# DLRM tower with two pairwise-interaction layers and a three-layer top network

A Trainium2 kernel in raw Bass, and a series of changes to it. Each change is traced through the code, then its result is given.

GpSimd gathers embedding rows, and the body walks 32 chunks of four embedding columns, two per loop turn. For chunk c + 1, VectorE multiplies field pairs and the tensor engine multiplies the products by `w0` into `cur_bank`, while chunk c's second layer runs in `act_bank` and `dve_bank`. ScalarE and VectorE weight those banks with `x0` into `parts`, and GpSimd folds `parts` in a three-level tree into `left`. Numbered slots fix where each engine issues its step within a chunk, and semaphores with per-chunk counts order the engines. After the loop the sums pass through the dense layers to the output.

## The inputs

The reference program's inputs, by name, type and shape:

~~~text
dense_ctx: float32 [512, 16]
ids: int32 [512, 32]
tbl_0: float32 [125000, 32]
tbl_1: float32 [1250, 32]
tbl_2: float32 [12500, 32]
tbl_3: float32 [12500, 32]
tbl_4: float32 [12500, 32]
tbl_5: float32 [12500, 32]
tbl_6: float32 [1250, 32]
tbl_7: float32 [1250, 32]
tbl_8: float32 [125000, 32]
tbl_9: float32 [1000, 32]
tbl_10: float32 [1250, 32]
tbl_11: float32 [1250, 32]
tbl_12: float32 [1000, 32]
tbl_13: float32 [125000, 32]
tbl_14: float32 [125000, 32]
tbl_15: float32 [125000, 32]
tbl_16: float32 [1250, 32]
tbl_17: float32 [1250, 32]
tbl_18: float32 [125000, 32]
tbl_19: float32 [125000, 32]
tbl_20: float32 [1250, 32]
tbl_21: float32 [12500, 32]
tbl_22: float32 [1000, 32]
tbl_23: float32 [12500, 32]
tbl_24: float32 [12500, 32]
tbl_25: float32 [1250, 32]
tbl_26: float32 [1000, 32]
tbl_27: float32 [1000, 32]
tbl_28: float32 [1000, 32]
tbl_29: float32 [1250, 32]
tbl_30: float32 [1000, 32]
tbl_31: float32 [1000, 32]
W_top1: float32 [272, 512]
b_top1: float32 [512]
W_top2: float32 [512, 256]
b_top2: float32 [256]
W_top3: float32 [256, 1]
L0_rec_filter_0: float32 [1, 1024, 128]
L0_rec_filter_1: float32 [1, 4096, 128]
~~~

## The kernel

This version passes the check below.

~~~python
from contextlib import ExitStack
import concourse.bass as bass
from concourse import mybir
FP32 = mybir.dt.float32
FP32R = mybir.dt.float32r
INT32 = mybir.dt.int32
ALU = mybir.AluOpType
ACT = mybir.ActivationFunctionType
B, F, D = 512, 32, 32
N1 = N2 = 128
DENSE, H1, H2 = 16, 512, 256
P = 128
BLOCKS = B // P
DC = 4
COLS = DC * P
CPB = D // DC
CHUNKS = BLOCKS * CPB
HG = COLS // N2
GROUPS = F // HG
EACH = GROUPS // 2
SHIFTS = F // 2
COPIES = P // F
UNROLL = 2
CPAIRS = DC // 2
TREE = 3
LEFTS = 2
STEPS = 5
DVE_PAIR = {0: (1,), 4: (2, 3), 8: (0,), 12: (4,)}
PAIR_ORDER = [step for steps in DVE_PAIR.values() for step in steps]
ACT_HIGH16, DVE_LOW16 = 9, 12
PE_PRODUCT = {17: 1, 18: 2, 20: 3, 22: 0, 23: 4}
PRODUCT_ORDER = list(PE_PRODUCT.values())
FIRST_PAIRS = [1, 0, 2, 3, 4]
FIRST_ORDER = [1, 2, 3, 4, 0]
ACT_HIGH, DVE_LOW, DVE_SUM = 25, 28, 0
ACT_X0 = 21
ACT_X4 = 29
ACT_TURN, PE_TURN, ACT_TURNED = 1, 6, 8
ACT_LEFT, DVE_TOTAL, DVE_FOLD = 20, 24, 28
DVE_Z1_HALF, DVE_Z1, DVE_Z2, PE_Z2, ACT_Z2 = 8, 12, 16, 22, 25
LAST_TABLES = 6
WARM_UP = 16
def dlrm_tower(nc, ids, tables, w0_ab, w0_ba, w0_half, w1, w_top1, b_top1, w_top2, b_top2, w_top3, dense_t,
               identity, parity, x0_dram, out):
    ctx = ExitStack()
    with ctx:
        def sb(name, shape, dt=FP32):
            return ctx.enter_context(nc.sbuf_tensor(name, shape, dt))
        def sem(name):
            return ctx.enter_context(nc.semaphore(name))
        ident = sb("ident", [P, P])
        ids_sb = sb("ids_sb", [P, BLOCKS, F], INT32)
        ids_next = sb("ids_next", [P, F], INT32)
        rows_next = sb("rows_next", [P, F, D])
        rows = sb("rows", [P, BLOCKS, F, D])
        x0 = [sb(f"x0_{i}", [P, F, DC]) for i in range(2)]
        turn_in = sb("turn_in", [P, DC * F])
        turned = sb("turned", [P, P])
        x4 = [sb(f"x4_{i}", [P, COLS]) for i in range(2)]
        shifts = [sb(f"shifts_{i}", [P, STEPS, COLS]) for i in range(2)]
        pair = [sb(f"pair_{i}", [P, COLS]) for i in range(STEPS - 1)]
        pair16_hl = sb("pair16_hl", [P, COLS], FP32R)
        w0_sb = sb("w0_sb", [P, STEPS - 1, N1])
        w0_t = sb("w0_t", [P, STEPS - 1, N1])
        w0_half_sb = sb("w0_half_sb", [P, N1])
        w0_half_r = sb("w0_half_r", [P, N1], FP32R)
        w0_half_hl = sb("w0_half_hl", [P, N1], FP32R)
        parity_sb = sb("parity_sb", [P, 2])
        w1_sb = sb("w1_sb", [P, F, N2])
        w1_high = sb("w1_high", [P, F * N2], FP32R)
        w1_low = sb("w1_low", [P, F * N2], FP32R)
        cur_high = [sb(f"cur_high_{i}", [P, COLS], FP32R) for i in range(2)]
        cur_low = [sb(f"cur_low_{i}", [P, COLS], FP32R) for i in range(2)]
        sum1 = sb("sum1", [P, BLOCKS, DC, P])
        acc = sb("acc", [P, 4, 2, N2])
        parts = [[sb(f"parts_{i}{j}", [P, EACH * HG * N2]) for j in range(2)] for i in range(2)]
        half = sb("half", [P, 1024 + 512])
        sum2 = sb("sum2", [P, BLOCKS, DC, N2])
        wt1 = sb("wt1", [P, 2, H1])
        wt1_dense = sb("wt1_dense", [DENSE, H1])
        wt2 = sb("wt2", [P, H1 // P, H2])
        wt3 = sb("wt3", [P, H2 // P])
        bt1 = sb("bt1", [P, H1 // P])
        bt2 = sb("bt2", [P, H2 // P])
        dense_sb = sb("dense_sb", [DENSE, B])
        z1 = sb("z1", [P, B])
        free = w1_sb[:].rearrange("p h n -> p (h n)")
        a1 = free[:, 0:H1 // P * B].rearrange("p (k b) -> p k b", b=B)
        a2 = free[:, H1 // P * B:(H1 + H2) // P * B].rearrange("p (k b) -> p k b", b=B)
        z1_half = free[:, (H1 + H2) // P * B:][:, 0:BLOCKS * 2 * P].rearrange("p (k h b) -> p k h b", k=BLOCKS, h=2)
        lefts = free[:, 0:LEFTS * DC * 2 * N2].rearrange("p (i t l n) -> p i t l n", i=LEFTS, t=DC, l=2)
        left = [lefts[:, i, :, :, :] for i in range(LEFTS)]
        z2, y_sb = pair[1], pair[0][0:1, 0:B]
        z2_half = free[:, H1 // P * B:(H1 + H2) // P * B].rearrange("p (k t n) -> p k t n", k=BLOCKS, t=2)
        z2_rows = rows_next[:].rearrange("p f d -> p (f d)")[:, 0:BLOCKS * N2].rearrange("p (k n) -> p k n", n=N2)
        first_x0 = parts[0][0][:, 0:DC * (F + SHIFTS)].rearrange("p (d f) -> p d f", d=DC)
        last_total = parts[0][0][:, 0:DC * N2]
        first_wide = [parts[1][i // 4][:, i % 4 * COLS:(i % 4 + 1) * COLS] for i in range(1 + STEPS)]
        def first_fields(step):
            first_field, field_step = (0, 0) if step < 0 else (SHIFTS, 0) if step == 0 else ((step - 1) * COPIES, 1)
            src = first_x0[:, 0, first_field:]
            return bass.AP(src.tensor, src.offset,
                           [[EACH * HG * N2, P], [F + SHIFTS, DC], [1, F], [field_step, COPIES]])
        def spread_out(step):
            return first_wide[1 + step].rearrange("p (d f i) -> p d f i", d=DC, f=F)
        bank = [ctx.enter_context(nc.psum_tensor(f"bank{i}", [P, COLS], FP32)) for i in range(8)]
        dve_bank, act_bank, cur_bank, x4_bank = bank[0:4], bank[4:6], bank[6], bank[7]
        turn_bank = cur_bank
        first_bank, warm_bank = [bank[5]] + dve_bank + [bank[4]], bank[7]
        def pair16_bank(chunk):
            if isinstance(chunk, int) and chunk == 0:
                return first_bank[FIRST_PAIRS.index(0) + 1]
            return cur_bank
        a1_bank, a2_bank, y_bank = [bank[4], bank[5], bank[7], dve_bank[0]], dve_bank[1:3], dve_bank[3]
        ids_in = sem("ids_in")
        w1_in = sem("w1_in")
        w0_in = sem("w0_in")
        top_in = sem("top_in")
        zeroed = sem("zeroed")
        w1_high_done = sem("w1_high_done")
        w1_low_done = sem("w1_low_done")
        w0_done = sem("w0_done")
        w0_half_high = sem("w0_half_high")
        first_fields_ready = sem("first_fields_ready")
        dve_wide = sem("dve_wide")
        act_wide = sem("act_wide")
        first_turned = sem("first_turned")
        x4_copied = sem("x4_copied")
        first_gathered = [sem("first_gathered"), sem("last_gathered")]
        gathered = sem("gathered")
        ids_moved = sem("ids_moved")
        rows_ready = sem("rows_ready")
        x0_ready = sem("x0_ready")
        turn_ready = sem("turn_ready")
        transposed = sem("transposed")
        turned_ready = sem("turned_ready")
        written = sem("written")
        loaded = sem("loaded")
        x4_loaded = sem("x4_loaded")
        x4_ready = sem("x4_ready")
        paired = sem("paired")
        high16 = sem("high16")
        low16 = sem("low16")
        multiplied = sem("multiplied")
        cur_high_ready = sem("cur_high_ready")
        cur_low_ready = sem("cur_low_ready")
        summed = sem("summed")
        for_dve = sem("for_dve")
        for_act = sem("for_act")
        mac = sem("mac")
        act_prod = sem("act_prod")
        tree = sem("tree")
        left_copied = sem("left_copied")
        left_free = sem("left_free")
        folded = sem("folded")
        last_tree = sem("last_tree")
        z1_step = sem("z1_step")
        z2_step = sem("z2_step")
        z2_turned = sem("z2_turned")
        z2_ready = sem("z2_ready")
        top_product = sem("top_product")
        top_relu = sem("top_relu")
        y_ready = sem("y_ready")
        y_out = sem("y_out")
        block = ctx.enter_context(nc.Block())
        MACS = HG * EACH
        PAIRS = CHUNKS * CPAIRS
        WRITES, LOADS = 2, STEPS
        def wait(eng, semaphore, value):
            if not isinstance(value, int) or value > 0:
                eng.wait_ge(semaphore, value)
        def block_of(chunk):
            if isinstance(chunk, int):
                return chunk // CPB
            return (chunk >> (CPB.bit_length() - 1)).with_bounds(min_val=0, max_val=BLOCKS - 1)
        def in_block(chunk):
            if isinstance(chunk, int):
                return chunk % CPB
            return (chunk & (CPB - 1)).with_bounds(min_val=0, max_val=CPB - 1)
        def products_before(chunk, step):
            if isinstance(chunk, int) and chunk < 2:
                return (chunk - 1) * STEPS + STEPS
            return (chunk - 1) * STEPS + PRODUCT_ORDER.index(step) + 1
        def paired_at(chunk, step):
            order = FIRST_PAIRS if isinstance(chunk, int) and chunk == 0 else PAIR_ORDER
            return chunk * STEPS + order.index(step) + 1
        def body_loop(eng, body):
            body(0, True, False)
            with eng.Fori(1, CHUNKS // UNROLL - 1) as turn:
                body(turn * UNROLL, False, False)
            body(CHUNKS - UNROLL, False, True)
        @block.sync
        def _(sp):
            sp.dma_start(ids_sb[:], ids.rearrange("(k p) f -> p k f", p=P)).then_inc(ids_in, 16)
            sp.dma_start(ident[:], identity).then_inc(w0_in, 16)
            sp.dma_start(w0_sb[:], w0_ab).then_inc(w0_in, 16)
            sp.dma_start(w0_t[:], w0_ba).then_inc(w0_in, 16)
            sp.dma_start(w0_half_sb[:], w0_half).then_inc(w0_in, 16)
            sp.dma_start(parity_sb[:], parity).then_inc(w0_in, 16)
            sp.dma_start(w1_sb[:], w1.rearrange("(h m) n -> m h n", h=F)).then_inc(w1_in, 16)
            sp.dma_start(wt1[:], w_top1[0:2 * P, :].rearrange("(k p) n -> p k n", p=P)).then_inc(top_in, 16)
            sp.dma_start(wt1_dense[:], w_top1[2 * P:, :]).then_inc(top_in, 16)
            sp.dma_start(wt2[:], w_top2.rearrange("(k p) n -> p k n", p=P)).then_inc(top_in, 16)
            sp.dma_start(wt3[:], w_top3).then_inc(top_in, 16)
            sp.dma_start(bt1[:], b_top1).then_inc(top_in, 16)
            sp.dma_start(bt2[:], b_top2).then_inc(top_in, 16)
            sp.dma_start(dense_sb[:], dense_t).then_inc(top_in, 16)
            def shift_through_dram(c, u):
                sp.wait_ge(turned_ready, c)
                to = x0_dram[u]
                for first_field, fields in ((0, F), (F, SHIFTS)):
                    if first_field > 0:
                        wait(sp, paired, (c - 1) * STEPS)
                    sp.dma_start(to[first_field:first_field + fields, :].rearrange("f (d b) -> (f d) b", d=DC),
                                 turned[0:fields * DC, :]).then_inc(written, 16)
                sp.wait_ge(written, c * (WRITES * 16))
                def load(dst, first_field, field_step, done):
                    src = bass.AP(to.tensor, to.offset + first_field * COLS,
                                  [[COLS, F], [field_step * COLS, COPIES], [1, COLS]])
                    sp.dma_start(dst, src).then_inc(done, 16)
                load(x4[u][:], 0, 0, x4_loaded)
                wait(sp, loaded, (c - 1) * (LOADS * 16))
                load(shifts[u][:, 0, :], SHIFTS, 0, loaded)
                for step in range(1, STEPS):
                    load(shifts[u][:, step, :], (step - 1) * COPIES, 1, loaded)
            shift_through_dram(1, 1)
            def body(first_chunk, first, last):
                for u in range(UNROLL):
                    if not last:
                        shift_through_dram(first_chunk + u + 2, u)
            body_loop(sp, body)
            sp.wait_ge(y_ready, 1)
            sp.dma_start(out.rearrange("b o -> o b"), y_sb).then_inc(y_out, 16)
            sp.wait_ge(y_out, 16)
        @block.gpsimd
        def _(pool):
            pool.wait_ge(ids_in, 16)
            for f in range(F):
                nc.gpsimd.indirect_dma_start(
                    out=rows[:, 0, f, :], out_offset=None, in_=tables[f],
                    in_offset=bass.IndirectOffsetOnAxis(ids_sb[:, 0, f:f + 1], 0)).then_inc(
                        first_gathered[f >= F - LAST_TABLES], 16)
            def sum_parts(chunk, pair_no, t):
                tile = pair_no * 2 + t % 2
                src, width, at = parts[t // 2 % 2][t % 2], EACH * HG * N2 // 2, 0
                if t % 2 == 0:
                    pool.wait_ge(act_prod, (pair_no + 1) * (2 * EACH))
                    pool.wait_ge(mac, (pair_no + 1) * (2 * MACS))
                for level in range(TREE):
                    if level > 0:
                        pool.wait_ge(tree, tile * TREE + level)
                    if level == TREE - 1:
                        dst = left[t // DC % LEFTS][:, t % DC, :, :].rearrange("p l n -> p (l n)")
                        if t % DC == 0:
                            pool.wait_ge(left_free, chunk + 1)
                    else:
                        dst = half[:, at:at + width]
                    nc.gpsimd.tensor_tensor(dst, src[:, 0:width], src[:, width:2 * width],
                                            ALU.add).then_inc(tree, 1)
                    src, at, width = dst, at + width, width // 2
            tiles = CPB * DC
            rows_at = tiles - 2 * DC - 7
            EARLY = F * (tiles - 1 - rows_at) // tiles
            late = {t: [] for t in range(tiles)}
            for f in range(EARLY, F):
                late[(f - EARLY) * (rows_at - 1) // (F - EARLY)].append(f)
            for f in range(EARLY):
                late[rows_at + 1 + f * (tiles - 1 - rows_at) // EARLY].append(f)
            def gather(f):
                nc.gpsimd.indirect_dma_start(
                    out=rows_next[:, f, :], out_offset=None, in_=tables[f],
                    in_offset=bass.IndirectOffsetOnAxis(ids_next[:, f:f + 1], 0)).then_inc(gathered, 16)
            def fetch_ids(k):
                nc.gpsimd.tensor_copy(ids_next[:], ids_sb[:, bass.ds(k, 1), :].rearrange(
                    "p o f -> p (o f)")).then_inc(ids_moved, 1)
                pool.wait_ge(ids_moved, k)
            def block_body(k, next_block, one_after):
                for t in range(tiles if next_block else tiles - 1):
                    sum_parts(k * CPB + t // DC, k * (tiles // 2) + t // 2, t)
                    if next_block and t == rows_at:
                        pool.wait_ge(gathered, (k + 1) * (F * 16))
                        nc.gpsimd.tensor_copy(
                            rows[:, bass.ds(k + 1, 1), :, :].rearrange("p o f d -> p (o f d)"),
                            rows_next[:].rearrange("p f d -> p (f d)")).then_inc(rows_ready, 1)
                        if one_after:
                            fetch_ids(k + 2)
                            pool.wait_ge(rows_ready, k + 2)
                    if (next_block and t < rows_at) or (one_after and t > rows_at):
                        for f in late[t]:
                            gather(f)
            pool.wait_ge(first_gathered[0], (F - LAST_TABLES) * 16)
            pool.wait_ge(first_gathered[1], LAST_TABLES * 16)
            nc.gpsimd.memset(half[:, 0:1], 0.0).then_inc(rows_ready, 1)
            fetch_ids(1)
            for f in range(EARLY):
                gather(f)
            with pool.Fori(0, BLOCKS - 2) as k:
                block_body(k, True, True)
            block_body(BLOCKS - 2, True, False)
            block_body(BLOCKS - 1, False, False)
        def rows_of(c):
            return rows[:, bass.ds(block_of(c), 1), :, bass.ds(in_block(c) * DC, DC)].rearrange("p o f d -> p (o f) d")
        def act_x0_waits(act, c):
            wait(act, act_prod, (c - 1) * (2 * EACH * CPAIRS))
            wait(act, mac, (c - 1) * (2 * MACS * CPAIRS))
        def act_x0(act, c, u):
            nc.scalar.copy(x0[u][:], rows_of(c)).then_inc(x0_ready, 1)
        def act_turn_waits(act, c):
            act.wait_ge(rows_ready, block_of(c) + 1)
            wait(act, transposed, c - 1)
        def act_turn(act, c):
            nc.scalar.copy(turn_in[:].rearrange("p (f d) -> p f d", d=DC), rows_of(c)).then_inc(turn_ready, 1)
        def act_turned(act, c):
            act.wait_ge(transposed, c)
            wait(act, written, (c - 1) * (WRITES * 16))
            nc.scalar.copy(turned[:], turn_bank[:, 0:P]).then_inc(turned_ready, 1)
        def act_x4(act, c, u):
            act.wait_ge(x4_loaded, c * 16)
            act.wait_ge(paired, c * STEPS)
            wait(act, folded, c - 2)
            nc.scalar.copy(x4_bank[:], x4[u][:]).then_inc(x4_ready, 1)
        def act_left(act, c, u, pairs_before):
            act.wait_ge(tree, (c + 1) * (DC * TREE))
            act.wait_ge(paired, pairs_before)
            nc.scalar.copy(x4_bank[:].rearrange("p (t n) -> p t n", t=DC),
                           left[u][:, :, 0, :]).then_inc(left_copied, 1)
        def act_high16(act, c):
            act.wait_ge(paired, paired_at(c, 0))
            wait(act, multiplied, products_before(c, 0))
            nc.scalar.copy(pair16_hl[:], pair16_bank(c)[:]).then_inc(high16, 1)
        def act_high(act, c, u):
            act.wait_ge(multiplied, (c + 1) * STEPS)
            wait(act, for_dve, (c - 1) * (2 * EACH * CPAIRS))
            nc.scalar.activation(cur_high[u][:], cur_bank[:], ACT.Relu).then_inc(cur_high_ready, 1)
        def act_spread(step):
            nc.scalar.copy(spread_out(step), first_fields(step)).then_inc(act_wide, 1)
        @block.scalar
        def _(act):
            act.wait_ge(w0_in, 5 * 16)
            nc.scalar.copy(w0_half_r[:], w0_half_sb[:]).then_inc(w0_half_high, 1)
            act.wait_ge(w1_in, 16)
            nc.scalar.copy(w1_high[:], w1_sb[:].rearrange("m h n -> m (h n)")).then_inc(w1_high_done, 1)
            act_turn_waits(act, 1)
            act_turn(act, 1)
            act.wait_ge(first_fields_ready, 3)
            act_spread(2)
            act.wait_ge(first_turned, 1)
            nc.scalar.copy(x4[0][:], first_bank[0][:]).then_inc(x4_copied, 1)
            act_spread(3)
            act_spread(4)
            act_turned(act, 1)
            act_x0(act, 0, 0)
            act_high16(act, 0)
            act_high(act, 0, 0)
            act_x4(act, 1, 1)
            def body(first_chunk, first, last):
                for u in range(UNROLL):
                    c = first_chunk + u
                    for q in range(CPAIRS):
                        pair_no = c * CPAIRS + q
                        if q == 0:
                            act.wait_ge(x0_ready, c + 1)
                        for e in range(EACH):
                            for ab in range(2):
                                slot = q * 2 * GROUPS + 4 * e + ab
                                if slot == ACT_X0 and not (last and u == UNROLL - 1):
                                    act_x0_waits(act, c + 1)
                                if slot == ACT_TURN and not last:
                                    act_turn_waits(act, c + 2)
                                if e == 0:
                                    wait(act, tree, (pair_no - 2) * (2 * TREE) + ab * TREE + 1)
                                act.wait_ge(for_act, (pair_no * EACH + e) * 2 + ab + 1)
                                for i in range(HG):
                                    h, at = 2 * e * HG + i, (e * HG + i) * N2
                                    ins = nc.scalar.activation(
                                        parts[q][ab][:, at:at + N2], act_bank[ab][:, i * N2:(i + 1) * N2],
                                        ACT.Copy, scale=x0[u][:, h, 2 * q + ab:2 * q + ab + 1])
                                ins.then_inc(act_prod, 1)
                                if slot == ACT_X0 and not (last and u == UNROLL - 1):
                                    act_x0(act, c + 1, 1 - u)
                                if slot == ACT_HIGH16 and not (last and u == UNROLL - 1):
                                    act_high16(act, c + 1)
                                if slot == ACT_HIGH and not (last and u == UNROLL - 1):
                                    act_high(act, c + 1, 1 - u)
                                if slot == ACT_TURN and not last:
                                    act_turn(act, c + 2)
                                if slot == ACT_LEFT and not (first and u == 0):
                                    act_left(act, c - 1, 1 - u,
                                             CHUNKS * STEPS if last and u == UNROLL - 1 else (c + 2) * STEPS)
                                if slot == ACT_X4 and not last:
                                    act_x4(act, c + 2, u)
                                if slot == ACT_TURNED and not last:
                                    act_turned(act, c + 2)
                                if slot == ACT_Z2 and last and u == UNROLL - 1:
                                    act.wait_ge(z2_turned, 1)
                                    nc.scalar.copy(z2[:, 0:B - P], turn_bank[:, 0:B - P]).then_inc(z2_ready, 1)
            body_loop(act, body)
            act.wait_ge(z2_turned, 2)
            nc.scalar.copy(z2[:, B - P:], turn_bank[:, B - P:]).then_inc(z2_ready, 1)
            act.wait_ge(top_in, 7 * 16)
            for i in range(H1 // P):
                act.wait_ge(top_product, i + 1)
                nc.scalar.activation(a1[:, i, :], a1_bank[i][:], ACT.Relu,
                                     bias=bt1[:, i:i + 1]).then_inc(top_relu, 1)
            for i in range(H2 // P):
                act.wait_ge(top_product, H1 // P + i + 1)
                nc.scalar.activation(a2[:, i, :], a2_bank[i][:], ACT.Relu,
                                     bias=bt2[:, i:i + 1]).then_inc(top_relu, 1)
            act.wait_ge(top_product, H1 // P + H2 // P + 1)
            nc.scalar.copy(y_sb, y_bank[0:1, :]).then_inc(y_ready, 1)
        def dve_pair(dve, c, u, step, turn=True):
            fields, shifted = x4_bank[:], shifts[u][:, step, :]
            if isinstance(c, int) and c == 0:
                i = FIRST_PAIRS.index(step) + 1
                dve.wait_ge(first_turned, 1 + i)
                dve.wait_ge(x4_copied, 1)
                fields, shifted = first_bank[i][:], x4[u][:]
            else:
                dve.wait_ge(loaded, c * (LOADS * 16))
                dve.wait_ge(x4_ready, c)
            if step == 0:
                dst = pair16_bank(c)
                if dst is cur_bank:
                    wait(dve, summed, c)
                    if turn:
                        dve.wait_ge(turned_ready, c + 1)
            else:
                wait(dve, multiplied, products_before(c, step))
                dst = pair[step - 1]
            nc.vector.tensor_tensor(dst[:], fields, shifted, ALU.mult).then_inc(paired, 1)
        def dve_low16(dve, c):
            dve.wait_ge(high16, c + 1)
            nc.vector.tensor_tensor(pair16_hl[P // 2:, :], pair16_bank(c)[P // 2:, :], pair16_hl[P // 2:, :].bitcast(FP32),
                                    ALU.subtract).then_inc(low16, 1)
        def dve_low(dve, c, u):
            dve.wait_ge(cur_high_ready, c + 1)
            wait(dve, for_dve, (c - 1) * (2 * EACH * CPAIRS))
            nc.vector.scalar_tensor_tensor(
                out=cur_low[u][:], in0=cur_bank[:], scalar=0.0, in1=cur_high[u][:].bitcast(FP32),
                op0=ALU.max, op1=ALU.subtract).then_inc(cur_low_ready, 1)
        def dve_sum(dve, c):
            s1 = sum1[:, bass.ds(block_of(c), 1), :, :].rearrange("p o d b -> p (o d b)")
            wait(dve, summed, c)
            nc.vector.scalar_tensor_tensor(
                out=s1, in0=cur_bank[:], scalar=0.0, in1=s1, op0=ALU.max, op1=ALU.add).then_inc(summed, 1)
        def dve_z2(dve, first_block, end_block):
            dve.wait_ge(folded, end_block * CPB)
            n = slice(first_block, end_block)
            nc.vector.tensor_tensor(z2_half[:, n, :, :], sum2[:, n, 0:2, :], sum2[:, n, 2:4, :],
                                    ALU.add).then_inc(z2_step, 1)
            dve.wait_ge(z2_step, 1 if first_block == 0 else 3)
            nc.vector.tensor_tensor(z2_rows[:, n, :], z2_half[:, n, 0, :], z2_half[:, n, 1, :],
                                    ALU.add).then_inc(z2_step, 1)
        def dve_total(dve, c, u):
            dve.wait_ge(left_copied, c + 1)
            half_total = x4_bank[:].rearrange("p (t n) -> p t n", t=DC)
            nc.vector.tensor_tensor(half_total, half_total, left[u][:, :, 1, :], ALU.add).then_inc(left_free, 1)
        def dve_fold(dve, c, k, total):
            dve.wait_ge(left_free, c + LEFTS + 1)
            s2 = sum2[:, bass.ds(k, 1), :, :].rearrange("p o t n -> p (o t n)")
            nc.vector.scalar_tensor_tensor(
                out=s2, in0=total, scalar=0.0, in1=s2, op0=ALU.max, op1=ALU.add).then_inc(folded, 1)
        @block.vector
        def _(dve):
            nc.vector.memset(sum1[:], 0.0).then_inc(zeroed, 1)
            nc.vector.memset(sum2[:], 0.0).then_inc(zeroed, 1)
            nc.vector.memset(acc[:, 0, 0, 0:1], 0.0).then_inc(left_free, LEFTS)
            dve.wait_ge(w0_in, 5 * 16)
            nc.vector.tensor_tensor(w0_sb[:], w0_sb[:], w0_t[:], ALU.add).then_inc(w0_done, 1)
            dve.wait_ge(w0_half_high, 1)
            dve.wait_ge(w0_done, 1)
            nc.vector.tensor_scalar(w0_t[:, 0, :], w0_half_sb[:], parity_sb[:, 0:1], None,
                                    ALU.mult).then_inc(w0_done, 1)
            dve.wait_ge(w0_done, 2)
            nc.vector.scalar_tensor_tensor(
                out=w0_half_hl[:], in0=w0_half_r[:].bitcast(FP32), scalar=parity_sb[:, 1:2], in1=w0_t[:, 0, :],
                op0=ALU.mult, op1=ALU.add).then_inc(w0_done, 1)
            dve.wait_ge(w1_high_done, 1)
            nc.vector.tensor_tensor(w1_low[:], w1_sb[:].rearrange("m h n -> m (h n)"), w1_high[:].bitcast(FP32),
                                    ALU.subtract).then_inc(w1_low_done, 1)
            dve.wait_ge(zeroed, 2)
            def first_copy(to, first_field, end_field):
                nc.vector.tensor_copy(
                    first_x0[:, :, to:to + end_field - first_field],
                    rows[:, 0, first_field:end_field, 0:DC].rearrange("p f d -> p d f")).then_inc(first_fields_ready, 1)
            dve.wait_ge(first_gathered[0], (F - LAST_TABLES) * 16)
            first_copy(0, 0, F - LAST_TABLES)
            first_copy(F, 0, SHIFTS)
            dve.wait_ge(first_gathered[1], LAST_TABLES * 16)
            first_copy(F - LAST_TABLES, F - LAST_TABLES, F)
            dve.wait_ge(first_fields_ready, 3)
            for step in (-1, 1, 0):
                nc.vector.tensor_copy(spread_out(step), first_fields(step)).then_inc(dve_wide, 1)
            for step in FIRST_PAIRS:
                dve_pair(dve, 0, 0, step)
            dve_low16(dve, 0)
            dve_low(dve, 0, 0)
            def body(first_chunk, first, last):
                for u in range(UNROLL):
                    c = first_chunk + u
                    for q in range(CPAIRS):
                        pair_no = c * CPAIRS + q
                        for e in range(EACH):
                            slot = q * 2 * GROUPS + 4 * e
                            if slot == DVE_SUM:
                                dve_sum(dve, c)
                            if slot == DVE_TOTAL and not (first and u == 0):
                                dve_total(dve, c - 1, 1 - u)
                            if not (last and u == UNROLL - 1):
                                for step in DVE_PAIR.get(slot, ()):
                                    dve_pair(dve, c + 1, 1 - u, step, turn=not last)
                                if slot == DVE_LOW16:
                                    dve_low16(dve, c + 1)
                                if slot == DVE_LOW:
                                    dve_low(dve, c + 1, 1 - u)
                            elif slot == DVE_Z1_HALF:
                                dve.wait_ge(summed, CHUNKS)
                                nc.vector.tensor_tensor(z1_half, sum1[:, :, 0:2, :], sum1[:, :, 2:4, :],
                                                        ALU.add).then_inc(z1_step, 1)
                            elif slot == DVE_Z1:
                                dve.wait_ge(z1_step, 1)
                                nc.vector.tensor_tensor(z1[:].rearrange("p (k b) -> p k b", k=BLOCKS),
                                                        z1_half[:, :, 0, :], z1_half[:, :, 1, :],
                                                        ALU.add).then_inc(z1_step, 1)
                            elif slot == DVE_Z2:
                                dve_z2(dve, 0, BLOCKS - 1)
                            if slot == DVE_FOLD and not (first and u == 0):
                                dve_fold(dve, c - 1, block_of(c - 1), x4_bank[:])
                            dve.wait_ge(for_dve, (pair_no * EACH + e + 1) * 2)
                            for n in range(e * HG, (e + 1) * HG):
                                for ab in range(2):
                                    i, h = n % HG, (2 * e + 1) * HG + n % HG
                                    before = dst = acc[:, u * CPAIRS + q, ab, :]
                                    if n == 0:
                                        before = parts[q][ab][:, 0:N2]
                                        dve.wait_ge(act_prod, pair_no * (2 * EACH) + ab + 1)
                                    else:
                                        dve.wait_ge(mac, pair_no * (2 * MACS) + 2 * n + ab - 1)
                                    if n == MACS - 1:
                                        dst = parts[q][ab][:, 0:N2]
                                    nc.vector.scalar_tensor_tensor(
                                        out=dst, in0=dve_bank[e % 2 * 2 + ab][:, i * N2:(i + 1) * N2],
                                        scalar=x0[u][:, h, 2 * q + ab:2 * q + ab + 1], in1=before, op0=ALU.mult,
                                        op1=ALU.add).then_inc(mac, 1)
            body_loop(dve, body)
            dve.wait_ge(act_prod, PAIRS * (2 * EACH))
            src, width = parts[CPAIRS - 1][1], EACH * HG * N2 // 2
            for level in range(TREE):
                if level == 0:
                    dve.wait_ge(mac, PAIRS * (2 * MACS))
                else:
                    dve.wait_ge(last_tree, level)
                dst = src[:, 0:width]
                if level == TREE - 1:
                    dst = left[(CHUNKS - 1) % LEFTS][:, DC - 1, :, :].rearrange("p l n -> p (l n)")
                nc.vector.tensor_tensor(dst, src[:, 0:width], src[:, width:2 * width], ALU.add).then_inc(last_tree, 1)
                width //= 2
            dve.wait_ge(last_tree, TREE)
            dve.wait_ge(tree, CHUNKS * (DC * TREE) - TREE)
            last_left = left[(CHUNKS - 1) % LEFTS]
            nc.vector.tensor_tensor(last_total.rearrange("p (t n) -> p t n", t=DC), last_left[:, :, 0, :],
                                    last_left[:, :, 1, :], ALU.add).then_inc(left_free, 1)
            dve_fold(dve, CHUNKS - 1, BLOCKS - 1, last_total)
            dve_z2(dve, BLOCKS - 1, BLOCKS)
        def pe_turn(pe, c):
            pe.wait_ge(turn_ready, c)
            wait(pe, summed, c - 1)
            nc.tensor.transpose(turn_bank[:, 0:P], turn_in[:], ident[:]).then_inc(transposed, 1)
        def pe_product(pe, c, step, order=PRODUCT_ORDER, turn=True):
            if step == order[0]:
                wait(pe, summed, c)
                if turn:
                    pe.wait_ge(turned_ready, c + 1)
                if pair16_bank(c) is cur_bank:
                    pe.wait_ge(low16, c + 1)
            if step == 0:
                pe.wait_ge(low16, c + 1)
                terms = [(w0_half_hl[:], pair16_hl[:])]
            else:
                pe.wait_ge(paired, paired_at(c, step))
                terms = [(w0_sb[:, step - 1, :], pair[step - 1][:])]
            for i, (filters, products) in enumerate(terms):
                ins = nc.tensor.matmul(cur_bank[:], filters, products, start=step == order[0] and i == 0,
                                       stop=step == order[-1] and i == len(terms) - 1)
            ins.then_inc(multiplied, 1)
        def pe_z2(pe, first_block, end_block):
            pe.wait_ge(z2_step, 2 if first_block == 0 else 4)
            for k in range(first_block, end_block):
                ins = nc.tensor.transpose(turn_bank[:, k * P:(k + 1) * P], z2_rows[:, k, :], ident[:])
            ins.then_inc(z2_turned, 1)
        def keep_busy(count, to):
            for _ in range(count):
                nc.tensor.matmul(to[:], w1_high[:, 0:P], w1_high[:, 0:COLS], start=True, stop=True)
        @block.tensor
        def _(pe):
            pe.wait_ge(w0_in, 5 * 16)
            pe.wait_ge(w0_done, 3)
            pe.wait_ge(w1_low_done, 1)
            pe.wait_ge(first_gathered[0], (F - LAST_TABLES) * 16)
            keep_busy(WARM_UP, warm_bank)
            for i, step in enumerate([-1] + FIRST_PAIRS):
                if step < 2:
                    pe.wait_ge(dve_wide, 1 + i)
                else:
                    pe.wait_ge(act_wide, step - 1)
                for d in range(DC):
                    ins = nc.tensor.transpose(first_bank[i][:, d * P:(d + 1) * P],
                                              first_wide[1 + step][:, d * P:(d + 1) * P], ident[:])
                ins.then_inc(first_turned, 1)
                if i == 1:
                    pe_turn(pe, 1)
            for step in FIRST_ORDER:
                pe_product(pe, 0, step, FIRST_ORDER)
            def body(first_chunk, first, last):
                for u in range(UNROLL):
                    c = first_chunk + u
                    for q in range(CPAIRS):
                        pair_no = c * CPAIRS + q
                        for e in range(EACH):
                            for ab, kind in ((0, 0), (0, 1), (1, 0), (1, 1)):
                                g = 2 * e + kind
                                if kind == 0:
                                    dst, ready = act_bank[ab], for_act
                                    wait(pe, act_prod, (pair_no * EACH + e - 1) * 2 + ab + 1)
                                else:
                                    dst, ready = dve_bank[e % 2 * 2 + ab], for_dve
                                    wait(pe, mac, (pair_no * EACH + e - 1) * (2 * HG))
                                t = 2 * q + ab
                                cols, fields = slice(t * P, (t + 1) * P), slice(g * COLS, (g + 1) * COLS)
                                slot = q * 2 * GROUPS + 4 * e + 2 * ab + kind
                                if slot == 0:
                                    pe.wait_ge(cur_high_ready, c + 1)
                                def product(cur_half, w1_half, **flags):
                                    return nc.tensor.matmul(dst[:], cur_half[u][:, cols], w1_half[:, fields], **flags)
                                product(cur_high, w1_high, start=True, stop=False)
                                if slot == 1:
                                    pe.wait_ge(cur_low_ready, c + 1)
                                    nc.tensor.matmul(act_bank[0][:], cur_low[u][:, 0:P], w1_high[:, 0:COLS],
                                                     start=False, stop=True).then_inc(for_act, 1)
                                product(cur_high, w1_low, start=False, stop=False)
                                if slot > 0:
                                    product(cur_low, w1_high, start=False, stop=True).then_inc(ready, 1)
                                if slot in PE_PRODUCT and not (last and u == UNROLL - 1):
                                    pe_product(pe, c + 1, PE_PRODUCT[slot], turn=not last)
                                if slot == PE_TURN and not last:
                                    pe_turn(pe, c + 2)
                                if slot == PE_Z2 and last and u == UNROLL - 1:
                                    pe_z2(pe, 0, BLOCKS - 1)
            body_loop(pe, body)
            pe.wait_ge(top_in, 7 * 16)
            pe.wait_ge(z1_step, 2)
            pe.wait_ge(act_prod, PAIRS * (2 * EACH))
            for i in range(H1 // P):
                n = slice(i * P, (i + 1) * P)
                if a1_bank[i] is x4_bank:
                    pe.wait_ge(folded, CHUNKS - 1)
                if i == H1 // P - 1:
                    pe.wait_ge(mac, PAIRS * (2 * MACS) - 2 * HG)
                nc.tensor.matmul(a1_bank[i][:], wt1[:, 0, n], z1[:], start=True, stop=False)
                nc.tensor.matmul(a1_bank[i][:], wt1_dense[:, n], dense_sb[:], start=False, stop=False)
            keep_busy(6, dve_bank[1])
            pe_z2(pe, BLOCKS - 1, BLOCKS)
            keep_busy(4, dve_bank[1])
            pe.wait_ge(z2_ready, 2)
            for i in range(H1 // P):
                n = slice(i * P, (i + 1) * P)
                nc.tensor.matmul(a1_bank[i][:], wt1[:, 1, n], z2[:], start=False, stop=True).then_inc(top_product, 1)
            for i in range(H2 // P):
                for k in range(H1 // P):
                    if i == 0:
                        pe.wait_ge(top_relu, k + 1)
                    ins = nc.tensor.matmul(a2_bank[i][:], wt2[:, k, i * P:(i + 1) * P], a1[:, k, :],
                                           start=k == 0, stop=k == H1 // P - 1)
                ins.then_inc(top_product, 1)
            for k in range(H2 // P):
                pe.wait_ge(top_relu, H1 // P + k + 1)
                ins = nc.tensor.matmul(y_bank[0:1, :], wt3[:, k:k + 1], a2[:, k, :], start=k == 0,
                                       stop=k == H2 // P - 1)
            ins.then_inc(top_product, 1)
def kernel(**inputs):
    import numpy as np
    import concourse.bacc as bacc
    from concourse.bass_utils import run_bass_kernel_spmd
    f0 = np.asarray(inputs["L0_rec_filter_0"]).reshape(F, F, N1)
    h, shift = np.arange(F)[:, None], np.arange(SHIFTS)[None, :]
    partner = (h + shift) % F
    def by_step(w):
        w = w.reshape(F, STEPS - 1, COPIES, N1).transpose(0, 2, 1, 3)
        return np.ascontiguousarray(w.reshape(P, STEPS - 1, N1))
    back = f0[partner, h]
    back[:, 0] = 0
    low_h = np.arange(F) % SHIFTS
    both = np.stack([f0[low_h, low_h + SHIFTS]] * 2 + [f0[low_h + SHIFTS, low_h]] * 2, axis=1)
    odd = np.arange(P) % 2
    arrays = {
        "ids_dram": np.ascontiguousarray(inputs["ids"]),
        "w0_ab_dram": by_step(f0[h, partner]),
        "w0_ba_dram": by_step(back),
        "w0_half_dram": np.ascontiguousarray(both.reshape(P, N1)),
        "parity_dram": np.stack([odd, 1 - 2 * odd], axis=1).astype(np.float32),
        "w1_dram": np.asarray(inputs["L0_rec_filter_1"]).reshape(F * N1, N2),
        "w_top1_dram": np.asarray(inputs["W_top1"]),
        "b_top1_dram": np.ascontiguousarray(np.asarray(inputs["b_top1"]).reshape(H1 // P, P).T),
        "w_top2_dram": np.asarray(inputs["W_top2"]),
        "b_top2_dram": np.ascontiguousarray(np.asarray(inputs["b_top2"]).reshape(H2 // P, P).T),
        "w_top3_dram": np.ascontiguousarray(np.asarray(inputs["W_top3"]).reshape(H2 // P, P).T),
        "dense_dram": np.ascontiguousarray(np.asarray(inputs["dense_ctx"]).T),
        "identity_dram": np.eye(P, dtype=np.float32),
    }
    for f in range(F):
        arrays[f"table_{f}_dram"] = np.asarray(inputs[f"tbl_{f}"])
    nc = bacc.Bacc("TRN2", target_bir_lowering=False, num_devices=1)
    ap = {n: nc.dram_tensor(n, a.shape, mybir.dt.from_np(a.dtype), kind="ExternalInput").ap()
          for n, a in arrays.items()}
    out = nc.dram_tensor("y_dram", (B, 1), FP32, kind="ExternalOutput").ap()
    x0_dram = nc.dram_tensor("x0_scratch", (2, F + SHIFTS, COLS), FP32, kind="Internal").ap()
    dlrm_tower(nc, ap["ids_dram"], [ap[f"table_{f}_dram"] for f in range(F)], ap["w0_ab_dram"], ap["w0_ba_dram"],
               ap["w0_half_dram"], ap["w1_dram"], ap["w_top1_dram"], ap["b_top1_dram"], ap["w_top2_dram"],
               ap["b_top2_dram"], ap["w_top3_dram"], ap["dense_dram"], ap["identity_dram"], ap["parity_dram"],
               x0_dram, out)
    r = run_bass_kernel_spmd(nc, [arrays], core_ids=[0])
    return r.results[0]["y_dram"]
~~~

## The check

Each version is built for the chip and then run in the instruction-level simulator with its race detector on. The run must end, and the outputs must be finite and agree with the reference within bounds. A version can fail by a data race (a PSUM bank conflict among them), a semaphore race, a deadlock, NaN or inf, wrong values, a read of memory that it has not written, or a refusal by the build. The simulator fills memory that was never written with NaN and refuses most reads of bytes that still belong to an earlier tile.

## Change 1, to the kernel above

~~~diff
--- before.py
+++ after.py
@@ -25,10 +25,12 @@
 TREE = 3
 LEFTS = 2
 STEPS = 5
+SPLIT = (1, 2)
 DVE_PAIR = {0: (1,), 4: (2, 3), 8: (0,), 12: (4,)}
 PAIR_ORDER = [step for steps in DVE_PAIR.values() for step in steps]
+ACT_PAIR_HIGH = {5: 1, 13: 2}
 ACT_HIGH16, DVE_LOW16 = 9, 12
-PE_PRODUCT = {17: 1, 18: 2, 20: 3, 22: 0, 23: 4}
+PE_PRODUCT = {17: 1, 19: 3, 21: 0, 23: 4, 24: 2}
 PRODUCT_ORDER = list(PE_PRODUCT.values())
 FIRST_PAIRS = [1, 0, 2, 3, 4]
 FIRST_ORDER = [1, 2, 3, 4, 0]
@@ -59,9 +61,13 @@
         x4 = [sb(f"x4_{i}", [P, COLS]) for i in range(2)]
         shifts = [sb(f"shifts_{i}", [P, STEPS, COLS]) for i in range(2)]
         pair = [sb(f"pair_{i}", [P, COLS]) for i in range(STEPS - 1)]
+        pair_high = {step: sb(f"pair_high_{step}", [P, COLS], FP32R) for step in SPLIT}
+        pair_low = {step: sb(f"pair_low_{step}", [P, COLS], FP32R) for step in SPLIT}
         pair16_hl = sb("pair16_hl", [P, COLS], FP32R)
         w0_sb = sb("w0_sb", [P, STEPS - 1, N1])
         w0_t = sb("w0_t", [P, STEPS - 1, N1])
+        w0_high = sb("w0_high", [P, len(SPLIT), N1], FP32R)
+        w0_low = sb("w0_low", [P, len(SPLIT), N1], FP32R)
         w0_half_sb = sb("w0_half_sb", [P, N1])
         w0_half_r = sb("w0_half_r", [P, N1], FP32R)
         w0_half_hl = sb("w0_half_hl", [P, N1], FP32R)
@@ -121,6 +127,7 @@
         w1_low_done = sem("w1_low_done")
         w0_done = sem("w0_done")
         w0_half_high = sem("w0_half_high")
+        w0_high_done = sem("w0_high_done")
         first_fields_ready = sem("first_fields_ready")
         dve_wide = sem("dve_wide")
         act_wide = sem("act_wide")
@@ -139,6 +146,8 @@
         x4_loaded = sem("x4_loaded")
         x4_ready = sem("x4_ready")
         paired = sem("paired")
+        pair_high_done = sem("pair_high_done")
+        pair_low_done = sem("pair_low_done")
         high16 = sem("high16")
         low16 = sem("low16")
         multiplied = sem("multiplied")
@@ -258,6 +267,13 @@
                     nc.gpsimd.tensor_tensor(dst, src[:, 0:width], src[:, width:2 * width],
                                             ALU.add).then_inc(tree, 1)
                     src, at, width = dst, at + width, width // 2
+            def pair_lows(c, which):
+                for i in which:
+                    step = SPLIT[i]
+                    pool.wait_ge(pair_high_done, (c - 1) * len(SPLIT) + i + 1)
+                    pool.wait_ge(multiplied, products_before(c, step))
+                    nc.gpsimd.tensor_tensor(pair_low[step][:], pair[step - 1][:], pair_high[step][:].bitcast(FP32),
+                                            ALU.subtract).then_inc(pair_low_done, 1)
             tiles = CPB * DC
             rows_at = tiles - 2 * DC - 7
             EARLY = F * (tiles - 1 - rows_at) // tiles
@@ -276,6 +292,10 @@
                 pool.wait_ge(ids_moved, k)
             def block_body(k, next_block, one_after):
                 for t in range(tiles if next_block else tiles - 1):
+                    if t % DC == DC - 1 and (next_block or t < tiles - DC - 1):
+                        pair_lows(k * CPB + t // DC + 2, (0,))
+                    if t % DC == 0 and (next_block or t < tiles - DC):
+                        pair_lows(k * CPB + t // DC + 1, range(1, len(SPLIT)))
                     sum_parts(k * CPB + t // DC, k * (tiles // 2) + t // 2, t)
                     if next_block and t == rows_at:
                         pool.wait_ge(gathered, (k + 1) * (F * 16))
@@ -294,6 +314,7 @@
             fetch_ids(1)
             for f in range(EARLY):
                 gather(f)
+            pair_lows(1, (0,))
             with pool.Fori(0, BLOCKS - 2) as k:
                 block_body(k, True, True)
             block_body(BLOCKS - 2, True, False)
@@ -324,6 +345,10 @@
             act.wait_ge(paired, pairs_before)
             nc.scalar.copy(x4_bank[:].rearrange("p (t n) -> p t n", t=DC),
                            left[u][:, :, 0, :]).then_inc(left_copied, 1)
+        def act_pair_high(act, c, step):
+            act.wait_ge(paired, paired_at(c, step))
+            wait(act, multiplied, products_before(c, step))
+            nc.scalar.copy(pair_high[step][:], pair[step - 1][:]).then_inc(pair_high_done, 1)
         def act_high16(act, c):
             act.wait_ge(paired, paired_at(c, 0))
             wait(act, multiplied, products_before(c, 0))
@@ -338,6 +363,8 @@
         def _(act):
             act.wait_ge(w0_in, 5 * 16)
             nc.scalar.copy(w0_half_r[:], w0_half_sb[:]).then_inc(w0_half_high, 1)
+            act.wait_ge(w0_done, 1)
+            nc.scalar.copy(w0_high[:], w0_sb[:, SPLIT[0] - 1:SPLIT[-1], :]).then_inc(w0_high_done, 1)
             act.wait_ge(w1_in, 16)
             nc.scalar.copy(w1_high[:], w1_sb[:].rearrange("m h n -> m (h n)")).then_inc(w1_high_done, 1)
             act_turn_waits(act, 1)
@@ -378,6 +405,8 @@
                                 ins.then_inc(act_prod, 1)
                                 if slot == ACT_X0 and not (last and u == UNROLL - 1):
                                     act_x0(act, c + 1, 1 - u)
+                                if slot in ACT_PAIR_HIGH and not (last and u == UNROLL - 1):
+                                    act_pair_high(act, c + 1, ACT_PAIR_HIGH[slot])
                                 if slot == ACT_HIGH16 and not (last and u == UNROLL - 1):
                                     act_high16(act, c + 1)
                                 if slot == ACT_HIGH and not (last and u == UNROLL - 1):
@@ -426,6 +455,8 @@
                         dve.wait_ge(turned_ready, c + 1)
             else:
                 wait(dve, multiplied, products_before(c, step))
+                if step in SPLIT:
+                    wait(dve, pair_low_done, (c - 2) * len(SPLIT) + SPLIT.index(step) + 1)
                 dst = pair[step - 1]
             nc.vector.tensor_tensor(dst[:], fields, shifted, ALU.mult).then_inc(paired, 1)
         def dve_low16(dve, c):
@@ -475,6 +506,9 @@
             nc.vector.scalar_tensor_tensor(
                 out=w0_half_hl[:], in0=w0_half_r[:].bitcast(FP32), scalar=parity_sb[:, 1:2], in1=w0_t[:, 0, :],
                 op0=ALU.mult, op1=ALU.add).then_inc(w0_done, 1)
+            dve.wait_ge(w0_high_done, 1)
+            nc.vector.tensor_tensor(w0_low[:], w0_sb[:, SPLIT[0] - 1:SPLIT[-1], :], w0_high[:].bitcast(FP32),
+                                    ALU.subtract).then_inc(w0_done, 1)
             dve.wait_ge(w1_high_done, 1)
             nc.vector.tensor_tensor(w1_low[:], w1_sb[:].rearrange("m h n -> m (h n)"), w1_high[:].bitcast(FP32),
                                     ALU.subtract).then_inc(w1_low_done, 1)
~~~

Pair products 1 and 2 gain `pair_high` copies on ScalarE and `pair_low` differences on GpSimd, `w0_high` and `w0_low` are prepared, and `PE_PRODUCT` is reordered. Two things are to be checked: whether every `pair_lows` wait can be met at its place in GpSimd's order ahead of `sum_parts`, and whether `dve_pair` rewrites `pair[step - 1]` only after the product, `act_pair_high` and `pair_lows` have read it.

`pair_lows(c, ...)` waits for `pair_high_done` at 2(c − 1) + i + 1. ScalarE gives that count at slot 5 (step 1) and slot 13 (step 2) of chunk c − 1. GpSimd asks for step 1 before tile 3 of chunk c − 2 (ahead of its loop for chunk 1) and for step 2 before tile 0 of chunk c − 1. ScalarE's slots 0 and 1 of chunk c − 1 need the `tree` counts of tiles 0 and 1 of chunk c − 2; tiles 2 and 3 are first needed at slots 16 and 17. The `multiplied` counts come from slots 17 to 24 of chunk c − 2, or from the prologue for chunk 1. Each wait is therefore fed by work that needs no later tile. The two bounds on `t` end both series at chunk 31.

`dve_pair` for chunk c waits for `pair_low_done` at 2(c − 2) + i + 1, the call for chunk c − 1 and that step. That call itself waited for the matching `pair_high_done`, so ScalarE's read is also over. With `PRODUCT_ORDER` [1, 3, 0, 4, 2], `multiplied` at 5(c − 1) + 1 or 5(c − 1) + 5 is chunk c − 1's product. Chunk 1 waits for 5, and chunk 0 has no split reader.

Verdict: it passes the check.

Result: the version passed the check.

## Change 2, to the kernel above

~~~diff
--- before.py
+++ after.py
@@ -25,17 +25,19 @@
 TREE = 3
 LEFTS = 2
 STEPS = 5
-DVE_PAIR = {0: (1,), 4: (2, 3), 8: (0,), 12: (4,)}
+SPLIT = (1, 2)
+DVE_PAIR = {0: (1,), 4: (0, 2), 8: (3,), 12: (4,)}
 PAIR_ORDER = [step for steps in DVE_PAIR.values() for step in steps]
-ACT_HIGH16, DVE_LOW16 = 9, 12
-PE_PRODUCT = {17: 1, 18: 2, 20: 3, 22: 0, 23: 4}
+ACT_PAIR_HIGH = {5: 1, 13: 2}
+ACT_HIGH16, DVE_LOW16 = 9, 16
+PE_PRODUCT = {17: 1, 19: 3, 22: 0, 23: 4, 24: 2}
 PRODUCT_ORDER = list(PE_PRODUCT.values())
 FIRST_PAIRS = [1, 0, 2, 3, 4]
 FIRST_ORDER = [1, 2, 3, 4, 0]
 ACT_HIGH, DVE_LOW, DVE_SUM = 25, 28, 0
 ACT_X0 = 21
 ACT_X4 = 29
-ACT_TURN, PE_TURN, ACT_TURNED = 1, 6, 8
+ACT_TURN, PE_TURN, ACT_TURNED = 1, 7, 9
 ACT_LEFT, DVE_TOTAL, DVE_FOLD = 20, 24, 28
 DVE_Z1_HALF, DVE_Z1, DVE_Z2, PE_Z2, ACT_Z2 = 8, 12, 16, 22, 25
 LAST_TABLES = 6
~~~

The slot constants move pair products, the turn, the low half of `pair16_hl` and the tensor engine's products, and two unused constants are added. Two things are to be checked: whether `turned_ready` can reach the value `dve_pair` awaits for step 0 before `act_high16` waits for that product, and whether `low16` can arrive in time for the first `pe_product` of each chunk.

ScalarE's prologue runs `act_turned(act, 1)`, so `turned_ready` is 1 when the body starts. `PAIR_ORDER` is now [1, 0, 2, 3, 4], and at slot 4 of chunk 0 VectorE issues step 0 of chunk 1. Its target is `cur_bank`, so it runs `dve.wait_ge(turned_ready, c + 1)`, a wait for 2. That increment is `act_turned` for chunk 2 at ScalarE's slot 9. The same slot holds `act_high16` for chunk 1, and the body tests `slot == ACT_HIGH16` first. `act_high16` waits for `paired` at 5 + 1 + 1 = 7, while `paired` is 6: five of chunk 0, and step 1 at slot 0.

The seventh `paired` needs `turned_ready` 2, which stands behind the wait for the seventh. The tensor engine turns at slot 7 and stops at slot 13, where it needs `mac` 16 and has 8. GpSimd needs `act_prod` 8 and has 6.

`dve_low16` at slot 16 precedes VectorE's wait for that slot's matmuls, so its position closes no circle. It needs `high16` 2, however, which the stuck `act_high16` never gives, and the run deadlocks.

Verdict: it deadlocks.

Result: the version deadlocked.

~~~text
DeadlockException: Deadlock detected!
simulate(): machine quiescent with 36 timeline(s) still parked — deadlock:
  core 0 I-1508: parked on SemWait { wait: SyncWait { sync_type: semaphore, id: 127, ant_name: Some("paired"), wait_mode: sem_ge_imm, wait_value: Some(7), wait_reg: None }, receive_overhead_ns: 4 }
  core 0 I-2428: parked on SemWait { wait: SyncWait { sync_type: semaphore, id: 122, ant_name: Some("turned_ready"), wait_mode: sem_ge_imm, wait_value: Some(2), wait_reg: None }, receive_overhead_ns: 7 }
  core 0 I-2431: parked on DeviceAcquire { device: Engine { engine: DVE, component: WAIT_STAGE }, role: OTHER, parts: DeviceParts { mask: 65535, mode: 0 } }
[cut]
~~~

## Change 3, on top of change 1

~~~diff
--- before.py
+++ after.py
@@ -610,6 +610,11 @@
             if step == 0:
                 pe.wait_ge(low16, c + 1)
                 terms = [(w0_half_hl[:], pair16_hl[:])]
+            elif step in SPLIT and not (isinstance(c, int) and c == 0):
+                i = SPLIT.index(step)
+                pe.wait_ge(pair_low_done, (c - 1) * len(SPLIT) + i + 1)
+                terms = [(w0_high[:, i, :], pair_high[step][:]), (w0_low[:, i, :], pair_high[step][:]),
+                         (w0_high[:, i, :], pair_low[step][:])]
             else:
                 pe.wait_ge(paired, paired_at(c, step))
                 terms = [(w0_sb[:, step - 1, :], pair[step - 1][:])]
@@ -628,7 +633,7 @@
         @block.tensor
         def _(pe):
             pe.wait_ge(w0_in, 5 * 16)
-            pe.wait_ge(w0_done, 3)
+            pe.wait_ge(w0_done, 4)
             pe.wait_ge(w1_low_done, 1)
             pe.wait_ge(first_gathered[0], (F - LAST_TABLES) * 16)
             keep_busy(WARM_UP, warm_bank)
~~~

From chunk 1 on, `pe_product` replaces the matmul of steps 1 and 2 with three matmuls over high and low parts, and the tensor engine waits for `w0_done` at 4. Two things are to be checked: whether `pair_low_done` covers the writes of both `pair_high` and `pair_low` and arrives without a cycle, and whether `multiplied` protects both buffers until their last matmul has read them.

`pair_lows` reads `pair_high[step]` after its `pair_high_done` wait and then increments `pair_low_done`. A count of 2(c − 1) + i + 1 thus stands behind both writes of that chunk and step. The tensor engine asks at slots 17 and 24 of chunk c − 1; the copies sit at ScalarE's slots 5 and 13 of that chunk. The GpSimd calls stand before tile 3 of chunk c − 2 and tile 0 of chunk c − 1, behind tiles that need no sums later than chunk c − 2's, and their `multiplied` counts predate chunk c − 1. No circle forms. `w0_done` reaches 4 with `w0_low`, which follows `w0_high_done`.

`ins.then_inc(multiplied, 1)` sits on the third matmul, and the Trainium skill's page "TensorE: Matmul & The Clock Gate" states that matmuls complete in program order. For chunk c + 1 with c at least 1, `act_pair_high` and `pair_lows` both wait for 5c + 1 (step 1) or 5c + 5 (step 2), which is chunk c's triple. `start` is set only on step 1's first matmul and `stop` only on step 2's third, so the nine matmuls form one accumulation group.

Verdict: it passes the check.

Result: the version passed the check.

## Change 4, on top of change 3

~~~diff
--- before.py
+++ after.py
@@ -350,7 +350,7 @@
             wait(act, multiplied, products_before(c, step))
             nc.scalar.copy(pair_high[step][:], pair[step - 1][:]).then_inc(pair_high_done, 1)
         def act_high16(act, c):
-            act.wait_ge(paired, paired_at(c, 0))
+            act.wait_ge(paired, c * STEPS + PAIR_ORDER.index(0) + 1)
             wait(act, multiplied, products_before(c, 0))
             nc.scalar.copy(pair16_hl[:], pair16_bank(c)[:]).then_inc(high16, 1)
         def act_high(act, c, u):
~~~

The `paired` wait in `act_high16` takes its position from `PAIR_ORDER` for every chunk, chunk 0 included, instead of from `paired_at`. Two things are to be checked: whether the count awaited for chunk 0, whose products follow `FIRST_PAIRS`, covers the write of step 0, and whether VectorE can reach that count without needing anything ScalarE issues after `act_high16`.

`PAIR_ORDER` is [1, 2, 3, 0, 4], so chunk 0's wait is 0 * 5 + 3 + 1 = 4. VectorE's prologue follows `FIRST_PAIRS` [1, 0, 2, 3, 4] and writes step 0 second, into `first_bank[2]`, the bank that `pair16_bank(0)` names. The Trainium skill's page "PSUM — Partial Sum Buffer" gives VectorE a strict FIFO queue, so a `paired` count of 4 stands behind steps 1, 0, 2 and 3. From chunk 1 on, `paired_at` already used `PAIR_ORDER`, and the value stays 5c + 4.

Those four products wait for `first_turned` 2 to 5 and `x4_copied` 1. Their `multiplied` value is (0 − 1) * 5 + 5 = 0 and their `pair_low_done` values are −3 and −2, so neither is a wait. `first_turned` 5 covers step 3's transposes, which need `act_wide` 2. ScalarE issues `act_spread(2)`, the `x4[0]` copy and `act_spread(3)` before `act_high16(act, 0)`. The interposed `pe_turn(pe, 1)` needs `turn_ready` 1, issued earlier still. VectorE first waits for `high16` in `dve_low16`, after all five products, so the count of 4 needs nothing behind ScalarE's wait.

Verdict: it passes the check.

Result: the version passed the check.
